# A change to a kernel

A Trainium2 kernel in Tile for eight cores. Each change is traced through the code before it is run; then its result is given, and at the end why.

## The inputs

From the reference program:

~~~python
kernel_name = 'mk_vit_tower_d1_tok_img512_r4_93eed6'
~~~

The reference program's inputs, by name, type and shape, before any split over the cores:

~~~text
x: bfloat16 [16, 3, 96, 96]
L0_tok_w: bfloat16 [128, 768]
L0_tok_b: bfloat16 [128]
L0_attn_w_q_u: bfloat16 [128, 512]
L0_attn_w_k_u: bfloat16 [128, 512]
L0_attn_w_v_u: bfloat16 [128, 512]
L0_attn_w_q_c: bfloat16 [128, 512]
L0_attn_w_k_c: bfloat16 [128, 512]
L0_attn_w_v_c: bfloat16 [128, 512]
L0_attn_w_out: bfloat16 [512, 128]
L0_ffn_Wg: bfloat16 [128, 8]
L0_ffn_W1: bfloat16 [8, 128, 512]
L0_ffn_b1: bfloat16 [8, 512]
L0_ffn_W2: bfloat16 [8, 512, 128]
L0_ffn_b2: bfloat16 [8, 128]
~~~

## The kernel

This version passes the check below.

~~~python
import concourse.bass as bass
from concourse import mybir
BF = mybir.dt.bfloat16
F32 = mybir.dt.float32
U32 = mybir.dt.uint32
ACT = mybir.ActivationFunctionType
ALU = mybir.AluOpType
AX = mybir.AxisListType
NEG = -1.0e30
EPS = 1e-5
EPS_HI = 0.0179443359375
EPS_LO = -5.5789947509765625e-05
def input_shard_spec():
    return {"x": (("core_a", "core_b", "hbm"), None, None, None)}
def kernel(tc, ins, outs):
    nc = tc.nc
    with (
        tc.sbuf_pool(name="sb", bufs=1) as sb,
        tc.psum_pool(name="ps", bufs=1) as ps,
        tc.manual_schedule(),
    ):
        _body(tc, nc, ins, outs, sb, ps)
def _body(tc, nc, ins, outs, sb, ps):
    x = ins["x"]
    out = outs[0]
    PE, DVE, AC, PL, SP = nc.tensor, nc.vector, nc.scalar, nc.gpsimd, nc.sync
    def f2(t):
        return t.rearrange("p a b -> p (a b)")
    def S(name, shape, dt=BF):
        return sb.tile(shape, dt, name=name)
    def P(name, shape, bank, dt=F32):
        return ps.tile(shape, dt, name=name, offset=bank * 2048)
    def mm(o, l, r, start, stop):
        PE.matmul(o, l, r, start=start, stop=stop, skip_group_check=True)
    w_sb = S("w_sb", [128, 2048])
    x_sb = S("x_sb", [128, 24, 96])
    wT = S("wT", [128, 16, 130])
    SP.dma_start(out=w_sb[:, 0:768], in_=ins["L0_tok_w"][:, :])
    xv = x[:, :, :, :].rearrange("b c (hp ph) w -> ph (b c hp) w", ph=16)
    ones1 = S("ones1", [128, 128])
    def fill_x(e, p0, p1, g, v):
        e.memset(x_sb[p0:p1, g:g + 6].rearrange("p a b -> p (a b)").bitcast(U32), v)
    PL.memset(ones1[:], 1.0)
    fill_x(DVE, 32, 64, 18, 0x3F803F80)
    DVE.memset(w_sb[:, 768:1016], 0.0)
    fill_x(DVE, 32, 64, 0, 0x3F803F80)
    fill_x(PL, 64, 128, 18, 0)
    fill_x(DVE, 64, 128, 0, 0)
    DVE.memset(w_sb[:, 1784:2048], 0.0)
    DVE.memset(wT[:, 7:16].rearrange("p a b -> p (a b)").bitcast(U32), 0)
    def load_x(e, c, g0, g1):
        e.dma_start(out=x_sb[16 * c:16 * c + 16, g0:g1, :], in_=xv[:, 6 * c + g0:6 * c + g1, :])
    load_x(AC, 0, 0, 24)
    load_x(SP, 1, 0, 24)
    load_x(SP, 2, 0, 6)
    load_x(PL, 2, 18, 24)
    PL.dma_start(out=w_sb[:, 768:769], in_=ins["L0_tok_b"][:].unsqueeze(1))
    AC.preload_act_table_set("natural_log_exp_and_others")
    wts = {}
    for nme in ["k_u", "q_u", "v_u", "q_c", "k_c", "w_out", "v_c"]:
        if nme == "w_out":
            wo = S("wo", [128, 4, 128])
            SP.dma_start(out=wo[:], in_=ins["L0_attn_w_out"][:, :].rearrange("(c p) e -> p c e", p=128))
            continue
        wts[nme] = S("w" + nme, [128, 512])
        SP.dma_start(out=wts[nme][:], in_=ins["L0_attn_w_" + nme][:, :])
    w1 = S("w1", [128, 8, 512])
    w2 = S("w2", [128, 32, 128])
    w1v = ins["L0_ffn_W1"][:, :, :].rearrange("e d f -> d e f")
    w2v = ins["L0_ffn_W2"][:, :, :].rearrange("e (fb f) d -> f (e fb) d", f=128)
    SP.dma_start(out=w1[:], in_=w1v)
    SP.dma_start(out=w2[:], in_=w2v)
    ident = S("ident", [128, 128])
    cmat = S("cmat", [128, 129])
    mq = S("mq", [128, 128])
    nid = S("nid", [128, 128])
    onesm = S("onesm", [128, 128])
    zero1 = S("zero1", [128, 1])
    maskc = S("maskc", [128, 4, 36])
    masks = S("masks", [128, 4, 36])
    maska = S("maska", [128, 36])
    maskr = S("maskr", [128, 36])
    a_t = S("a_t", [128, 8, 64])
    vuT = S("vuT", [128, 4, 2, 64])
    p_bds = [S(f"p_bd{i}", [128, 4, 72]) for i in range(2)]
    vT = S("vT", [128, 4, 2, 64])
    sq = S("sq", [128, 2, 64])
    b1t = S("b1t", [128, 128])
    b2t = S("b2t", [128, 128])
    two72 = S("two72", [128, 72])
    epst = S("epst", [128, 1], F32)
    wg = S("wg", [128, 8])
    mhalf = S("mhalf", [72, 1], F32)
    PL.memset(mhalf[:], -0.5)
    DVE.memset(zero1[:], 0.0)
    DVE.memset(cmat[:, 128:129], 1.0 / 128)
    DVE.memset(epst[:], EPS)
    DVE.memset(onesm[:], 1.0 / 128)
    DVE.memset(sq[:], 0.0)
    PL.affine_select(
        out=ident[:], in_=ones1[:], pattern=[[-1, 128]], compare_op=ALU.is_equal,
        fill=0.0, base=0, channel_multiplier=1,
    )
    PL.memset(b1t[:], 0.0)
    PL.dma_start(out=wg[:], in_=ins["L0_ffn_Wg"][:, :])
    PL.dma_start(out=b1t[0:32, :], in_=ins["L0_ffn_b1"][:, :].rearrange("e (fb f) -> (e fb) f", f=128))
    mrs = S("mrs", [128, 72])
    epsr = S("epsr", [128, 1])
    DVE.memset(mrs[:], 0.0)
    DVE.memset(epsr[:], 0.0)
    DVE.memset(epsr[0:1], EPS_HI)
    DVE.memset(epsr[32:33], EPS_LO)
    DVE.tensor_scalar(cmat[:, 0:128], ident[:], 1.0 / 128, None, ALU.subtract)
    for im in range(2):
        sl = slice(64 * im, 64 * im + 64)
        PL.affine_select(
            out=masks[sl], in_=zero1[sl].unsqueeze(1).broadcast_to([64, 4, 36]),
            pattern=[[0, 4], [-1, 36]], compare_op=ALU.is_gt, fill=NEG, base=0, channel_multiplier=1,
        )
    for im in range(2):
        sl = slice(64 * im, 64 * im + 64)
        PL.affine_select(
            out=maska[sl], in_=ones1[sl, 0:36], pattern=[[1, 36]], compare_op=ALU.is_ge,
            fill=0.0, base=0, channel_multiplier=-1,
        )
    for im in range(2):
        sl = slice(64 * im, 64 * im + 64)
        PL.affine_select(
            out=maskc[sl], in_=zero1[sl].unsqueeze(1).broadcast_to([64, 4, 36]),
            pattern=[[0, 4], [-1, 36]], compare_op=ALU.is_ge, fill=NEG, base=0, channel_multiplier=1,
        )
    PL.memset(b2t[:], 0.0)
    for t in p_bds:
        PL.memset(t[:], 0.0)
    PL.memset(two72[:], 2.0)
    PL.dma_start(out=b2t[0:8, :], in_=ins["L0_ffn_b2"][:, :])
    ndum = [0]
    def warm(n, bank):
        dm = P(f"dm{ndum[0]}", [128, 128], bank)
        ndum[0] += 1
        for _ in range(n):
            mm(dm[:], ones1[:], ones1[:], True, True)
    warm(21, 7)
    DVE.tensor_copy(w_sb[:, 1016:1784], w_sb[:, 0:768])
    DVE.memset(vuT[:], 0.0)
    def wv(q, n):
        return w_sb[:, q:q + 16 * n - 15:16]
    e0, e1 = AC.copy, DVE.tensor_copy
    pw = P("pwS", [64, 2, 129], 0)
    mm(pw[0:63, 0, :], wv(7, 63), cmat[:], True, True)
    mm(pw[0:63, 1, :], wv(15, 63), cmat[:], True, True)
    e0(wT[0:63, 7:16:8, 0:129], pw[0:63])
    for g, (a, b, c, d, ev) in enumerate([
        (1, 2, 9, 10, e1), (2, 4, 10, 12, e0), (4, 6, 12, 14, e1), (6, None, 14, 2, e0),
    ]):
        st = 1 if b else -6
        qs = range(a, b or -1, st)
        n = len(qs)
        pw = P(f"pwT{g}", [128, 2, 129], g + 1)
        for j, q in enumerate(qs):
            mm(pw[:, j, :], wv(q, 128), cmat[:], True, True)
        ev(wT[:, a:b:st, 0:129], pw[:, 0:n])
        ev(wT[0:64, c:d:st, 0:129], pw[64:128, 0:n])
    qord = [7, 15, 1, 9, 2, 3, 10, 11, 4, 5, 12, 13, 6, 0, 14, 8]
    x4 = x_sb[:, :, :].rearrange("p h (wp q) -> p q (h wp)", q=16)
    hT = P("hT", [128, 72], 6)
    def xs(q):
        return x4[0:128, q].rearrange("p (b t) -> p b t", t=36)[:, 0:4:3]
    for i, q in enumerate(qord):
        mm(hT[:].rearrange("p (b t) -> p b t", b=2), wT[0:128, q, 0:128], xs(q), i == 0, i == 15)
    hc = S("hc", [128, 72])
    sqv = sq[:, :, 0:36]
    AC.copy(hc[:], hT[:])
    AC.activation(sqv, hT[:].rearrange("p (a b) -> p a b", a=2), ACT.Square)
    hlo = S("hlo", [128, 72])
    DVE.memset(a_t[:], 0.0)
    DVE.memset(vT[:], 0.0)
    DVE.tensor_scalar(mq[:], ident[:], -0.25, None, ALU.mult)
    DVE.tensor_scalar(nid[:], ident[:], -1.0, None, ALU.mult)
    wgm = P("wgm", [128, 80], 3)
    mrp = wgm[0:1, 8:80]
    def mrow(i0, i1):
        for i in range(i0, i1):
            q = qord[i]
            mm(mrp.rearrange("p (b t) -> p b t", b=2), wT[0:128, q, 128:129], xs(q), i == 0, i == 15)
    pj = {}
    vb = P("vb", [128, 384], 4)
    varp = vb[:, 0:73]
    part = {"k_u": vb[:, 128:200], "v_u": vb[:, 256:328]}
    def proj(nme, bank):
        pt = P("p" + nme, [128, 4, 72], bank)
        for blk in range(4):
            o = part[nme][:] if blk == 0 and nme in part else pt[:, blk, :]
            mm(o, wts[nme][:, 128 * blk:128 * blk + 128], hc[:], True, True)
        pj[nme] = pt
    mrow(0, 8)
    proj("k_u", 0)
    mm(varp[:, 0:72], onesm[:], sqv, True, True)
    mm(varp[:, 72:73], sq[:].rearrange("p a b -> p (a b)"), onesm[:, 0:1], True, True)
    proj("v_u", 1)
    proj("q_c", 5)
    proj("q_u", 2)
    lnv = S("lnv", [128, 73], F32)
    rst = S("rst", [128, 73], F32)
    qk = {n: S("s" + n, [128, 4, 72]) for n in ["k_u", "q_u", "q_c", "k_c"]}
    AC.activation(qk["k_u"][:, 0], part["k_u"][:], ACT.Copy, scale=1.0 / 16)
    AC.activation(lnv[:], varp[:], ACT.Ln, bias=epst[:])
    AC.copy(vuT[:, 0, :, 0:36], part["v_u"][:].rearrange("p (b c) -> p b c", b=2))
    AC.activation(rst[:], lnv[:], ACT.Exp, scale=-0.5)
    rcol = rst[:, 72:73]
    rb = rst[:, 0:72].unsqueeze(1).broadcast_to([128, 4, 72])
    DVE.tensor_scalar(qk["k_u"][:, 1:4], pj["k_u"][:, 1:4], 1.0 / 16, None, ALU.mult)
    DVE.tensor_copy(vuT[:, 1:4, :, 0:36], pj["v_u"][:, 1:4].rearrange("p a (b c) -> p a b c", b=2))
    DVE.tensor_tensor(qk["q_c"][:], pj["q_c"][:], rb, ALU.mult)
    DVE.tensor_tensor(qk["q_u"][:], pj["q_u"][:], rb, ALU.mult)
    DVE.tensor_tensor(hlo[:], hT[:], hc[:], ALU.subtract)
    wgc = S("wgc", [128, 9])
    DVE.memset(wgc[:, 8:9], 0.0)
    wgp = wgm[:, 0:8]
    mrow(8, 16)
    mm(wgp, cmat[:, 0:128], wg[:], True, True)
    AC.preload_act_table_set("exp_and_others")
    PL.tensor_scalar(maskr[:], maska[:], rcol, None, ALU.mult)
    womn = S("womn", [128, 4])
    wt = wo
    n = 128
    while n > 16:
        n //= 2
        nx = S(f"wt{n}", [128, 4, n], F32)
        PL.tensor_tensor(nx[:], wt[:, :, 0:n], wt[:, :, n:2 * n], ALU.add)
        wt = nx
    def scores(p, hp, lname, rname, start):
        for hh in range(4):
            for im in range(2):
                mm(
                    p[64 * im:64 * im + 36, 36 * hh:36 * hh + 36],
                    qk[lname][64 * hp:64 * hp + 64, hh, 36 * im:36 * im + 36],
                    qk[rname][64 * hp:64 * hp + 64, hh, 36 * im:36 * im + 36],
                    start, True,
                )
    sg = P("sg", [128, 2, 512], 0)
    for hp in range(2):
        mm(sg[:, hp, 0:144], ident[:], f2(masks[:]), True, False)
    aps = []
    for hp, bank in ((0, 5), (1, 4)):
        a = P(f"ap{hp}", [128, 144], bank)
        for hh in range(4):
            for im in range(2):
                mm(
                    a[64 * im:64 * im + 64, 36 * hh:36 * hh + 36],
                    vuT[64 * hp:64 * hp + 64, hh, im],
                    qk["q_c"][64 * hp:64 * hp + 64, hh, 36 * im:36 * im + 36],
                    True, True,
                )
        aps.append(a)
    for hp in range(2):
        scores(sg[:, hp, :], hp, "k_u", "q_u", False)
    proj("k_c", 6)
    proj("v_c", 2)
    scp = [P(f"sc{hp}", [128, 144], (7, 0)[hp]) for hp in range(2)]
    def cmask(hp):
        for im in range(2):
            sl = slice(64 * hp, 64 * hp + 64)
            mm(scp[hp][64 * im:64 * im + 64], ident[sl, sl], f2(maskc[sl]), True, False)
    th = S("th", [128, 2, 4, 36])
    for hp in range(2):
        AC.activation(f2(th[:, hp]), sg[:, hp, 0:144], ACT.Tanh, scale=rcol)
    for hp in range(2):
        DVE.tensor_tensor(
            a_t[:, 4 * hp:4 * hp + 4, 0:36],
            aps[hp][:].rearrange("p (b c) -> p b c", b=4),
            maskr[:].unsqueeze(1).broadcast_to([128, 4, 36]),
            ALU.mult,
        )
    DVE.tensor_copy(wgc[:, 0:8], wgp)
    wos = S("wos", [128, 4], F32)
    DVE.tensor_tensor(qk["k_c"][:], pj["k_c"][:], rb, ALU.mult)
    DVE.tensor_reduce(wos[:], wt[:], AX.X, ALU.add)
    DVE.tensor_scalar(womn[:], wos[:], -1.0 / 128, None, ALU.mult)
    sus = []
    for hp, bank in ((0, 5), (1, 4)):
        su = P(f"su{hp}", [128, 4, 36], bank)
        sus.append(su)
    def s_u(hp, rhs, start):
        for hh in range(4):
            for im in range(2):
                sl = slice(64 * im, 64 * im + 64)
                mm(sus[hp][sl, hh, :], a_t[sl, 4 * hp + hh, :], rhs(sl, hh), start and hh == 0, not start)
    for hp in range(2):
        s_u(hp, lambda sl, hh: ones1[sl, 0:36], True)
        if hp:
            cmask(0)
        s_u(hp, lambda sl, hh: th[sl, hp, hh, :], False)
    cmask(1)
    for hp in range(2):
        scores(scp[hp], hp, "q_c", "k_c", False)
    t2 = S("t2", [128, 2, 144], F32)
    pv = pj["v_c"][:].rearrange("p a (b c) -> p a b c", b=2)
    AC.copy(vT[:, 0:2, :, 0:36], pv[:, 0:2])
    for hp in range(2):
        AC.activation(t2[:, hp], f2(sus[hp][:]), ACT.Tanh, scale=1.0 / 32)
    AC.copy(vT[:, 2:4, :, 0:36], pv[:, 2:4])
    AC.copy(mrs[0:1], mrp)
    vws = [S(f"vw{i}", [128, 4, 128]) for i in range(2)]
    def vhead(hp, hh):
        return vT[64 * hp:64 * hp + 64, hh].rearrange("p a b -> p (a b)")
    vwp0a = P("vwp0a", [128, 2, 128], 1)
    vwp1a = P("vwp1a", [128, 2, 128], 6)
    vwpt = [[vwp0a], [vwp1a]]
    def vwp(h0, h1):
        for mean in (False, True):
            for hh in range(h0, h1):
                for hp in range(2):
                    sl = slice(64 * hp, 64 * hp + 64)
                    o = vwpt[hp][hh // 2][:, hh % 2, :]
                    r = womn[sl, hh:hh + 1].broadcast_to([64, 128]) if mean else wo[sl, hh, :]
                    mm(o, vhead(hp, hh), r, not mean and hh % 2 == 0, mean)
    vwp(0, 2)
    AC.activation(vws[0][:, 0:2], vwp0a[:], ACT.Copy, scale=rcol)
    wotp = P("wotp", [128, 4, 128], 2)
    woT = S("woT", [128, 4, 128])
    def wo_t(h0, h1):
        for hh in range(h0, h1):
            mm(wotp[:, hh, :] if hh < 3 else gwp[:, 64:192], wo[:, hh, :], ident[:], True, True)
    u = S("u", [128, 2, 144])
    for hp in range(2):
        DVE.scalar_tensor_tensor(u[:, hp], t2[:, hp], 1.0, f2(sus[hp][:]), ALU.add, ALU.mult)
    gw = S("gw", [128, 68])
    b1c = gw[:, 0:32]
    wog = gw[:, 32:68].rearrange("p (e h) -> p h e", h=4)
    gwp = P("gwp", [128, 192], 4)
    for hp in range(2):
        mm(scp[hp][:], mq[:], u[:, hp], False, False)
        wo_t(*((0, 3), (3, 4))[hp])
    AC.copy(woT[:, 0:3], wotp[:, 0:3])
    m = S("m", [128, 2, 4])
    zv = [t[:].rearrange("p (h k) -> p h k", k=36) for t in scp]
    for hp in range(2):
        DVE.tensor_reduce(m[:, hp], zv[hp], AX.X, ALU.max)
    def sub_max(hp):
        mm(zv[hp], nid[:], m[:, hp].unsqueeze(2).broadcast_to([128, 4, 36]), False, True)
    DVE.tensor_scalar(gw[:, 64:68], wos[:], 1.0 / 128, None, ALU.mult)
    DVE.tensor_copy(woT[:, 3], gwp[:, 64:192])
    for hp in range(2):
        sub_max(hp)
    gwv = gwp[:, 32:64].rearrange("p (e h) -> p h e", h=4)
    vwp0b = P("vwp0b", [128, 2, 128], 1)
    vwp1b = P("vwp1b", [128, 2, 128], 5)
    vwpt[0].append(vwp0b)
    vwpt[1].append(vwp1b)
    vwp(2, 4)
    mm(gwp[:, 0:32], b1t[:], ident[:, 0:32], True, True)
    for hh in range(4):
        mm(gwv[:, hh, :], woT[:, hh, :], wgc[:, 0:8], True, True)
    vgpt = [P(f"vgp{hp}", [128, 36], (6, 2)[hp]) for hp in range(2)]
    vgps = [t[:, 0:36].rearrange("p (h e) -> p h e", e=9) for t in vgpt]
    vwg = S("vwg", [128, 8, 9])
    pe = S("pe", [128, 2, 36, 4])
    sm = S("sm", [128, 2, 4], F32)
    rs = S("rs", [128, 2, 4])
    pn = S("pn", [128, 2, 36, 4])
    for hp in range(2):
        AC.activation(pe[:, hp].rearrange("p k h -> p h k"), zv[hp], ACT.Exp, scale=0.125)
    AC.activation(vws[1][:, 0:2], vwp1a[:], ACT.Copy, scale=rcol)
    AC.copy(gw[:, 0:64], gwp[:, 0:64])
    accb = P("acc", [72, 384], 7)
    acc = accb[:, 0:129]
    def fill(n):
        for _ in range(n):
            mm(accb[:, 256:384], two72[:], ones1[:], False, False)
    mm(acc[:, 128:129], two72[:], epsr[:], True, True)
    mm(accb[:, 256:384], two72[:], ones1[:], True, False)
    mm(acc[:, 0:128], hc[:], ident[:], True, False)
    mm(acc[:, 0:128], hlo[:], ident[:], False, False)
    AC.activation(vws[1][:, 2:4], vwp1b[:], ACT.Copy, scale=rcol)
    AC.activation(vws[0][:, 2:4], vwp0b[:], ACT.Copy, scale=rcol)
    for hp in range(2):
        DVE.tensor_reduce(sm[:, hp], pe[:, hp].rearrange("p k h -> p h k"), AX.X, ALU.add)
    for hp in range(2):
        with nc.allow_low_precision(reason="softmax weights are rounded to bf16 next"):
            DVE.reciprocal(rs[:, hp], sm[:, hp])
    for hp in range(2):
        DVE.tensor_tensor(pn[:, hp], pe[:, hp], rs[:, hp].unsqueeze(1).broadcast_to([128, 36, 4]), ALU.mult)
    for _ in range(2):
        mm(accb[0:64, 256:384], two72[:, 0:64], ones1[:], False, False)
    for hp in range(2):
        p_bd = p_bds[hp]
        ptps = [P(f"ptp{hp}{im}", [128, 4, 36], ((4, 3), (5, 0))[hp][im]) for im in range(2)]
        for im in range(2):
            for hh in range(4):
                mm(ptps[im][64 * im:64 * im + 36, hh, :], pn[:, hp, :, hh],
                   ident[:, 64 * im:64 * im + 36], True, True)
        for h0 in (0, 2):
            DVE.tensor_copy(p_bd[0:36, h0:h0 + 2, 0:36], ptps[0][0:36, h0:h0 + 2])
            AC.copy(p_bd[64:100, h0:h0 + 2, 36:72], ptps[1][64:100, h0:h0 + 2])
    for hp in range(2):
        for hh in range(4):
            mm(vgps[hp][:, hh, :], vhead(hp, hh), wog[64 * hp:64 * hp + 64, hh, :], True, True)
    for hp in range(2):
        DVE.tensor_scalar(vwg[:, 4 * hp:4 * hp + 4], vgps[hp], rcol, None, ALU.mult)
    lg = P("lg", [72, 9], 1)
    mm(lg[:], hc[:], wgc[:], True, False)
    mm(lg[:, 8:9], mrs[:], ones1[:, 0:1], False, False)
    for h in range(8):
        mm(acc[:, 0:128], p_bds[h // 4][:, h % 4, :], vws[h // 4][:, h % 4, :], False, h == 7)
    for h in range(8):
        mm(lg[:], p_bds[h // 4][:, h % 4, :], vwg[:, h, :], False, h == 7)
    groups = [(1, 1, 3), (2, 2, 3), (4, 3, 3), (1, 1, 3), (2, 2, 3), (4, 2, 2), (6, 1, 1)]
    b0s = [sum(nb * per for _, nb, per in groups[:i]) for i in range(len(groups))]
    fps = {}
    def region(gi):
        bank, nb, per = groups[gi]
        fps[gi] = P(f"f{gi}", [128, nb, 512], bank)
    def bias(gi, ks=None):
        bank, nb, per = groups[gi]
        if ks is None:
            region(gi)
        for k in ks or range(nb):
            s0 = b0s[gi] + k * per
            mm(fps[gi][:, k, 0:144 * per], b1t[:], ident[:, s0:s0 + per].unsqueeze(2).broadcast_to([128, per, 144]), True, False)
    def lay_bias(gi, ks=None):
        bank, nb, per = groups[gi]
        region(gi)
        for k in ks or range(nb):
            s0 = b0s[gi] + k * per
            DVE.tensor_copy(
                fps[gi][:, k, 0:144 * per].rearrange("p (a b) -> p a b", a=per),
                b1c[:, s0:s0 + per].unsqueeze(2).broadcast_to([128, per, 144]),
            )
    ss = S("ss", [72, 1], F32)
    sq2 = S("sq2", [72, 129])
    rs2 = S("rs2", [72, 1], F32)
    h2s = S("h2s", [72, 128])
    mx8 = S("mx8", [72, 8], F32)
    df = S("df", [72, 1], F32)
    idf = S("idf", [72, 72])
    dgt = S("dgt", [72, 72])
    hsr = S("hsr", [72, 128])
    hsn = S("hsn", [72, 128])
    xT = S("xT", [128, 2, 72])
    AC.activation(sq2[:], acc, ACT.Square, scale=128 ** -0.5, accum_out=ss[:])
    PL.tensor_tensor(rs2[:], ss[:], mhalf[:], ALU.pow)
    for gi in (1, 2):
        bias(gi)
    AC.copy(h2s[:], acc[:, 0:128])
    DVE.max(mx8[:], lg[:, 0:8])
    DVE.tensor_tensor(df[:], mx8[:, 0:1], mx8[:, 1:2], ALU.subtract)
    mcol = S("mcol", [72, 1], F32)
    DVE.tensor_copy(mcol[:], lg[:, 8:9])
    DVE.tensor_scalar(idf[:], ident[0:72, 0:72], df[:], 0.5, ALU.mult, ALU.mult)
    AC.activation(dgt[:], idf[:], ACT.Tanh, scale=rs2[:])
    DVE.tensor_scalar(hsr[:], h2s[:], rs2[:], 0.5, ALU.mult, ALU.mult)
    DVE.tensor_scalar(hsn[:], h2s[:], rs2[:], -0.5, ALU.mult, ALU.mult)
    AC.preload_act_table_set("gelu_and_others")
    xTp = P("xTp", [128, 2, 72], 0)
    mm(xTp[:], hsr[:], ident[0:72, 0:72].unsqueeze(1).broadcast_to([72, 2, 72]), True, False)
    for i in range(2):
        mm(xTp[:, i], (hsr, hsn)[i][:], dgt[:], False, True)
    bias(0)
    DVE.tensor_copy(xT[:], xTp[:])
    mdg = S("mdg", [72, 72])
    DVE.tensor_scalar(mdg[:], ident[0:72, 0:72], mcol[:], None, ALU.mult)
    def ffn1(gi):
        bank, nb, per = groups[gi]
        for j in range(nb * per):
            blk = b0s[gi] + j
            mm(fps[gi][:, j // per, 144 * (j % per):144 * (j % per) + 144],
               w1[:, blk // 4, 128 * (blk % 4):128 * (blk % 4) + 128], f2(xT[:]), False, True)
    gs = {}
    gv = {}
    def gelu(gi):
        bank, nb, per = groups[gi]
        n = nb * per
        g = S(f"g{gi}", [128, n, 144])
        AC.activation(g[:].rearrange("p (a b) c -> p a (b c)", a=nb), fps[gi][:, :, 0:144 * per], ACT.Gelu)
        gv[gi] = g
    accT = P("accT", [128, 72], 0)
    def ffn2(gi, j0=0):
        bank, nb, per = groups[gi]
        n = nb * per
        for j in range(j0, n):
            blk = b0s[gi] + j
            if gi < 5:
                mm(accT[:], w2[:, blk, :], gs[gi, j], blk == 0, blk == b0s[5] - 1)
            else:
                mm(acc[:, 0:128], gs[gi, j], w2[:, blk, :], False, False)
    def gsum(gi, j0=0, j1=None):
        j1 = j1 or gv[gi].shape[1]
        t = S(f"gs{gi}_{j0}", [128, j1 - j0, 72])
        DVE.tensor_tensor(t[:], gv[gi][:, j0:j1, 0:72], gv[gi][:, j0:j1, 72:144], ALU.add)
        for j in range(j0, j1):
            gs[gi, j] = t[:, j - j0, :]
    def both(gi, j, last):
        for i in range(2):
            mm(acc[:, 0:128], gv[gi][:, j, 72 * i:72 * i + 72], w2[:, b0s[gi] + j, :], False, last and i == 1)
    for gi in range(3):
        ffn1(gi)
        gelu(gi)
    mm(acc[:, 0:128], mdg[:], ones1[0:72, :], False, False)
    mm(acc[:, 0:128], two72[:], b2t[:], False, False)
    lay_bias(3)
    gsum(0)
    ffn1(3)
    gelu(3)
    ffn2(0)
    gsum(1)
    bias(4)
    ffn1(4)
    gelu(4)
    ffn2(1)
    gsum(2, 0, 5)
    gsum(2, 5, 9)
    lay_bias(6)
    bias(5)
    ffn1(5)
    gelu(5)
    ffn2(2)
    ffn1(6)
    gelu(6)
    gsum(3)
    ffn2(3)
    for j in range(2):
        for i in range(2):
            mm(accT[:], w2[:, b0s[4] + j, :], gv[4][:, j, 72 * i:72 * i + 72], False, False)
    gsum(4, 2, 6)
    ffn2(4, 2)
    gsum(5, 1, 4)
    accS = S("accS", [128, 72])
    DVE.tensor_copy(accS[:], accT[:])
    both(5, 0, False)
    both(6, 0, False)
    for j in range(1, 4):
        mm(acc[:, 0:128], gs[5, j], w2[:, b0s[5] + j, :], False, False)
    mm(acc[:, 0:128], accS[:], ident[:], False, True)
    ob = S("ob", [72, 128])
    AC.copy(ob[:], acc[:, 0:128])
    every = S("every", [36, 8, 256])
    with tc.collective(replica_groups=[list(range(8))], shared_outs=[every[:]], sems=1) as cc:
        (recv,) = cc.sems
        inc = cc.remote_dma_broadcast_einops(
            every[:], ob[:], remote_sem=recv, repeat="R (q two) f -> S q R (two f)", sizes={"two": 2}
        )
        cc.wait_inc(recv, inc, acquire=[every[:]])
    SP.dma_start(out=out[:, :, :].flatten().rearrange("(r q f) -> q r f", r=8, q=36), in_=every[:])
~~~

## The check

Each version is built for the chip and then run in the instruction-level simulator with its race detector on. The run must end, and the outputs must be finite and agree with the reference within bounds. A version can fail by a data race, a semaphore race, a deadlock, NaN or inf, wrong values, a read of memory that it has not written, or a refusal by the build. The simulator fills memory that was never written with NaN and refuses most reads of bytes that still belong to an earlier tile. Tile gives a tile its slot at its first write; tiles of one tag take their slots in the order in which the code first writes them, while other ready work may be reordered; a deadlock over slots is found when the kernel is built. The race detector takes semaphore waits and drains, with what follows from them, as order. Queue order serves between TensorE's matmuls and transposes, except in the row-tile case below; on another engine it does not order a compute instruction's write after an earlier compute instruction's read, whatever the distance. It also counts as data races, when nothing orders them, two engines on one PSUM bank and 32-partition quadrant, reads included; two matmuls from different row tiles of one tiling mode into one bank and quadrant; and two Pool instructions in which different Q7 cores both read or both write the same 16 partitions, the cores being counted from each operand's start partition. A wait on an engine's compute instruction covers its earlier compute instructions. Most reads of SBUF or PSUM bytes last written under another tensor's name are refused, padding included.

## Change 1, to the kernel above

~~~diff
--- before.py
+++ after.py
@@ -186,7 +186,7 @@
     pj = {}
     vb = P("vb", [128, 384], 4)
     varp = vb[:, 0:73]
-    part = {"k_u": vb[:, 128:200], "v_u": vb[:, 256:328]}
+    part = {"k_u": P("pk0", [128, 72], 6)[:], "v_u": vb[:, 256:328]}
     def proj(nme, bank):
         pt = P("p" + nme, [128, 4, 72], bank)
         for blk in range(4):
~~~

### Trace

1. The diff has one hunk, one line. `part["k_u"]` changes from `vb[:, 128:200]`, in bank 4, to a new tile `P("pk0", [128, 72], 6)[:]`. `P` gives it offset 6 * 2048 = 12288 in `ps`, shape [128, 72] fp32, 288 bytes per partition. `part["v_u"]` stays at `vb[:, 256:328]`. No semaphore, SBUF tile or index is touched.

2. Who writes and reads the new tile? `proj("k_u", 0)` takes `o = part[nme][:] if blk == 0 and nme in part`, so blk 0 writes `pk0` and blks 1, 2, 3 write `pt[:, blk, :]` in bank 0. The only reader is `AC.activation(qk["k_u"][:, 0], part["k_u"][:], ACT.Copy, scale=1.0 / 16)`. Shapes match: 72 columns, 128 partitions. PE writes PSUM and ScalarE reads it, which is legal. Start is True, so every element is written before that read. The operands themselves are sound.

3. Who else owns bank 6 then? `hT = P("hT", [128, 72], 6)` has offset 12288 and 288 bytes, exactly the same bytes. It is written by the 16 matmuls over `qord`, with start at i == 0 and stop at i == 15. Later bank 6 tiles are `pk_c`, `vwp1a` and `vgp0`.

4. Is `hT` dead when `proj("k_u", 0)` begins? Its readers are `AC.copy(hc[:], hT[:])`, the Square into `sqv`, and `DVE.tensor_tensor(hlo[:], hT[:], hc[:], ALU.subtract)`. The first two stand before the projection. The third stands well after it, behind the `q_c` and `q_u` multiplies. So `hT` is live across the first write of `pk0`.

5. What does that first write need? The slot goes to `pk0` at its first write, and a tile's release depends on all of its accessors. The accessors of `hT` include the `hlo` subtract, so the blk 0 matmul of `k_u` on PE waits for that DVE instruction.

6. Can DVE reach `hlo` first? The kernel runs under `tc.manual_schedule()`, with each engine's code order taken as written. In DVE order, after `nid`, come:
   - `DVE.tensor_scalar(qk["k_u"][:, 1:4], pj["k_u"][:, 1:4], ...)`, reading what blks 1 to 3 write;
   - the `vuT[:, 1:4, ...]` copy from `pj["v_u"]`;
   - the `q_c` and `q_u` multiplies, reading `rb`;
   - then `hlo`.

   The first of these needs PE matmuls that stand behind blk 0 of `k_u` in PE's queue. PE matmuls start and complete in program order, as the Trainium skill's PSUM page states, so blks 1 to 3 cannot pass blk 0.

7. The cycle is therefore: PE blk 0 of `k_u` waits for DVE `hlo`; `hlo` waits behind the DVE scale of `pj["k_u"][:, 1:4]`; that scale waits for PE blks 1 to 3; those wait behind blk 0. A second arm closes likewise: `rb` needs `rst`, from `lnv`, from `varp`, whose two matmuls follow `proj("k_u", 0)` on PE.

8. Could the handover instead be allowed with `hT` still to be read? Then `hlo` would read bytes last written under the name `pk0`, which is refused. That outcome would need the new owner to ignore a later accessor of the old one, whereas the release is described as depending on all accessors. The cycle comes first.

9. Other bank 6 users: `proj("k_c", 6)` comes after the Copy of `pk0` in code, and that Copy sits early in the ScalarE queue, so this handover alone closes. In bank 4, `vb` merely loses a column range that nothing else used; `varp` takes columns 0 to 72 and `v_u` columns 256 to 327, disjoint as before. The earlier `pwT3` at bank 4 is evacuated by `e0` before `vb` is written.

10. Weighing: operand legality and initialization hold, and the remaining bank handovers are sound. The decisive fault is certain on the written order: `pk0` claims the bytes of `hT` while `hlo` is still to read them, and `hlo` is queued behind consumers of matmuls that follow `pk0`'s first write. A deadlock over the slot, found when the kernel is built, is forecast; a refused stale read is the lesser alternative.

Verdict before the run: it deadlocks (chance of passing: 3 in 100).

### Result

The version deadlocked.

~~~text
concourse.bass_interp.DeadlockException: Deadlock detected!
Tile pk0_271 (needed by I-281, InstMatmult from kernel.py::34) is waiting for a slot of tag 'offset=12288 bytes=2048 bufs=1 align_bytes=32' of pool 'ps' (bufs=1); all of that tag's slots are held by hT_244.
If the tiles on a line above must be live at the same time, raise bufs= for their tag or give some of them another tag.
If tiles on the same bytes must be live at the same time, give one of them other bytes, for example with offset= or a larger ring window.
Core 0, ins I-282, InstMatmult from kernel.py::34 deadlocked waiting for instruction I-281, InstMatmult from kernel.py::34 to start in instruction I-282
Core 0, ins I-283, InstMatmult from kernel.py::34 deadlocked waiting for instruction I-282, InstMatmult from kernel.py::34 to start in instruction I-283
~~~

## Trying a fix

Step 7 found this cycle: `pk0_271`, needed by matmul I-281, waits for the slot at `offset=12288` that `hT_244` holds; I-282 and I-283 queue behind. The `hlo` subtract must precede the `k_u` scale on DVE, which lets `pk0` keep its own bank 6 tile.

~~~diff
--- before.py
+++ after.py
@@ -178,4 +178,5 @@
     DVE.tensor_scalar(mq[:], ident[:], -0.25, None, ALU.mult)
     DVE.tensor_scalar(nid[:], ident[:], -1.0, None, ALU.mult)
+    DVE.tensor_tensor(hlo[:], hT[:], hc[:], ALU.subtract)
     wgm = P("wgm", [128, 80], 3)
     mrp = wgm[0:1, 8:80]
@@ -214,5 +215,4 @@
     DVE.tensor_tensor(qk["q_c"][:], pj["q_c"][:], rb, ALU.mult)
     DVE.tensor_tensor(qk["q_u"][:], pj["q_u"][:], rb, ALU.mult)
-    DVE.tensor_tensor(hlo[:], hT[:], hc[:], ALU.subtract)
     wgc = S("wgc", [128, 9])
     DVE.memset(wgc[:, 8:9], 0.0)
~~~

The moved subtract needs only `hT`, the copy into `hc` and the Square's turn on the bank, all ahead of `proj("k_u", 0)`. DVE can therefore release `hT` before it needs any projection, and `pk0` gets its slot. Its single reader, the ScalarE Copy, precedes `proj("k_c", 6)`, so the next handover closes. The values and the PSUM total stay the same. The remaining risk is a hidden second wait between queues; none shows in the written order. Chance of passing: 93 in 100.

The patched version passed the check.

The run confirms that the cycle is gone and that no second fault appears in the simulator; the patched version was not run on a chip. The patch cures the fault and keeps the change whole. Blk 0 of `k_u` now waits for the `hlo` subtract, which it does not in the kernel above. "must precede" holds only while `pk0` stays in bank 6; a bank whose earlier tile has no such late reader would also serve.

## Why change 1 failed

The deciding rule, that a slot is handed over only when its holder is released and that the release depends on all accessors, comes from the description of Tile and from the message. Before the change, the next new tile in bank 6 was that of `proj("k_c", 6)`. There `hlo`, with everything ahead of it on DVE and the ScalarE work behind `rb`, needs of PE only matmuls queued ahead of that tile's first write, so the wait could end.

On a chip. The build stops while the instructions are being ordered, so no program exists and nothing reaches a chip.

The trace in hindsight. The forecast was right, by the real cause; steps 4 to 7 decided it. Recounted, 12288 and 288 bytes hold, and so does the DVE order in step 6. The patched version, which moves only the `hlo` subtract, bears this out.

Step 3 is false in "Later bank 6 tiles are `pk_c`, `vwp1a` and `vgp0`": `f2`, from group (4, 3, 3), spans banks 4, 5 and 6, and `f6`, from (6, 1, 1), is in bank 6. Neither affects the cycle.

The result settles the doubt of step 8: the handover waits for `hT`, and the stale read is never reached. Apart from that lesser alternative, no second fault was named. No step rested on left-out lines.

To carry over. When a tile is given bytes that an earlier tile holds, find the earlier tile's accesses on every engine and check that none of them depends, through its data or through its engine's queue, on the new tile's first write or on instructions queued behind that write.
